# A change to a kernel

A Trainium2 kernel in Tile. Each change is traced through the code before it is run; then its result is given, and at the end why.

## The inputs

From the reference program:

~~~python
kernel_name = 'mk_conv_attn_hybrid_d4_conv_nchw96_1eb0de'
~~~

The reference program's inputs, by name, type and shape:

~~~text
x: float32 [4, 96, 64, 64]
L0_conv_in_norm_g: float32 [96]
L0_conv_in_norm_b: float32 [96]
L0_conv_in_proj_w: float32 [384, 96]
L0_conv_conv_w: float32 [192, 1, 3, 3]
L0_conv_conv_b: float32 [192]
L0_conv_x_proj_w: float32 [4, 38, 192]
L0_conv_dt_w: float32 [4, 192, 6]
L0_conv_dt_b: float32 [4, 192]
L0_conv_A_logs: float32 [768, 16]
L0_conv_Ds: float32 [768]
L0_conv_out_norm_g: float32 [192]
L0_conv_out_norm_b: float32 [192]
L0_conv_out_proj_w: float32 [96, 192]
L1_conv_weight: float32 [96, 96, 3, 3]
L1_conv_bias: float32 [96]
L1_conv_offset_w: float32 [18, 96, 3, 3]
L1_conv_offset_b: float32 [18]
L1_conv_mask_w: float32 [9, 96, 3, 3]
L1_conv_mask_b: float32 [9]
L2_attn_w1: float32 [192, 96]
L2_attn_bn1_gamma: float32 [192]
L2_attn_bn1_beta: float32 [192]
L2_attn_bn1_mean: float32 [192]
L2_attn_bn1_var: float32 [192]
L2_attn_r: float32 [192, 192]
L2_attn_i: float32 [192, 192]
L2_attn_rb: float32 [192]
L2_attn_ib: float32 [192]
L2_attn_w2: float32 [96, 192]
L2_attn_bn2_gamma: float32 [96]
L2_attn_bn2_beta: float32 [96]
L2_attn_bn2_mean: float32 [96]
L2_attn_bn2_var: float32 [96]
L2_ffn_W1: float32 [384, 96]
L2_ffn_b1: float32 [384]
L2_ffn_W2: float32 [96, 384]
L2_ffn_b2: float32 [96]
L3_attn_Wqkv: float32 [96, 288]
L3_attn_bqkv: float32 [288]
L3_attn_Wff: float32 [96, 96]
L3_attn_bff: float32 [96]
L3_ffn_W1: float32 [384, 96]
L3_ffn_b1: float32 [384]
L3_ffn_W2: float32 [96, 384]
L3_ffn_b2: float32 [96]
~~~

## The kernel

This version passes the check below. Parts that the changes do not touch are left out, as marked.

~~~python
from contextlib import ExitStack
import numpy as np
import concourse.bass as bass
import concourse.tile as tile
from concourse import mybir
F32 = mybir.dt.float32
F16 = mybir.dt.float16
BF16 = mybir.dt.bfloat16
F8 = mybir.dt.float8e5
I32 = mybir.dt.int32
U32 = mybir.dt.uint32
AF = mybir.ActivationFunctionType
ALU = mybir.AluOpType
PSUM = bass.MemoryType.PSUM
DRAM = bass.MemoryType.DRAM
B, C, H, W = 4, 96, 64, 64
L = H * W
DI, NS, R, KG = 192, 16, 6, 4
D2 = DI - 128
T = 1024
NT = L // T
CH = 512
NCH = L // CH
NR = CH // W
PW = W + 2
GW = W + 3
GE = GW * GW
D8 = 8
NG = DI // 64
NX = 2 * NS + R + 1
# ... lines 31 to 33 left out
def prepare(x, **w):
# ... lines 35 to 38 left out
    def put(col, v):
        vecs[: v.shape[0], col] = v
# ... lines 41 to 44 left out
    put(V_CBC, np.concatenate([cb[128:], cb[128:]]))
    put(V_OGA, w["L0_conv_out_norm_g"][:128])
    put(V_OGC, w["L0_conv_out_norm_g"][128:])
    put(V_OBA, w["L0_conv_out_norm_b"][:128])
    put(V_OBC, w["L0_conv_out_norm_b"][128:])
    put(V_L1B, w["L1_conv_bias"])
    for q in range(3):
        put(V_F2B1 + q, w["L2_ffn_b1"][q * 128 : (q + 1) * 128])
        put(V_F3B1 + q, w["L3_ffn_b1"][q * 128 : (q + 1) * 128])
    put(V_F2B2, w["L2_ffn_b2"])
    put(V_F3B2, w["L3_ffn_b2"])
    put(V_BFF, w["L3_attn_bff"])
    vecs[NX - 1, V_X1] = 1.0
    wi = w["L0_conv_in_proj_w"].T
    a["w_in"] = c(np.concatenate([wi[:, :128], wi[:, 128:192], wi[:, 128:192], wi[:, 192:]], axis=1))
    cw = w["L0_conv_conv_w"].reshape(DI, 9).T
    a["cw"] = c(np.concatenate([cw, cw[:, 128:]], axis=1))
    xp = w["L0_conv_x_proj_w"]
    xp = np.concatenate([xp[:, R:], xp[:, :R], np.zeros((KG, 1, DI), f)], axis=1).transpose(0, 2, 1)
    a["xp_a"] = c(xp[:, :128].transpose(1, 0, 2))
    a["xp_c"] = c(np.stack([np.concatenate([xp[2 * p, 128:], xp[2 * p + 1, 128:]]) for p in range(2)], axis=1))
    dtw = np.concatenate([w["L0_conv_dt_w"], w["L0_conv_dt_b"][:, :, None]], axis=2)
    a["dtw"] = c(dtw.transpose(2, 0, 1))
    al = w["L0_conv_A_logs"].reshape(KG, DI // D8, D8, NS)
    a["al"] = c(al.transpose(3, 2, 0, 1).reshape(128, KG * DI // D8))
    ds = w["L0_conv_Ds"].reshape(KG, NG, 64).transpose(2, 1, 0)
    a["ds"] = c(np.concatenate([ds, ds]))
    wo = w["L0_conv_out_proj_w"].T
    a["wo_a"] = c(wo[:128])
    a["wo_c"] = c(wo[128:])
    ow = w["L1_conv_offset_w"].reshape(18, C, 9)
    om = np.concatenate([ow[0::2], ow[1::2], w["L1_conv_mask_w"].reshape(9, C, 9)])
    a["wom"] = c(om.transpose(1, 2, 0))
    ob = w["L1_conv_offset_b"]
    put(V_OMB, np.concatenate([ob[0::2], ob[1::2], w["L1_conv_mask_b"]]))
    a["wdc"] = c(w["L1_conv_weight"].reshape(C, C, 9).transpose(1, 2, 0))
    a["vecs"] = vecs
    a["w1"] = c(w["L2_attn_w1"].T)
    a["bn2"] = c(np.stack([w["L2_attn_bn2_" + q] for q in ("gamma", "beta", "mean", "var")]))
    a["bn1"] = c(np.stack([w["L2_attn_bn1_" + q] for q in ("gamma", "beta", "mean", "var")]))
    a["rdid"] = c(np.stack([np.diagonal(w["L2_attn_r"]), np.diagonal(w["L2_attn_i"])]))
    a["rbib"] = c(np.stack([w["L2_attn_rb"], w["L2_attn_ib"]]))
    a["w2"] = c(w["L2_attn_w2"].T.reshape(2, 96, C).transpose(1, 0, 2))
    for n in (2, 3):
        a[f"f{n}w1"] = c(w[f"L{n}_ffn_W1"].T)
        a[f"f{n}w2"] = c(w[f"L{n}_ffn_W2"].T.reshape(3, 128, C).transpose(1, 0, 2))
    wq = np.concatenate([w["L3_attn_Wqkv"], w["L3_attn_bqkv"][None]], axis=0)
    a["wkv"] = c(wq[:, 96:])
    a["wqT"] = c(wq[:, :96].T)
    a["wff"] = c(w["L3_attn_Wff"])
    a["ident"] = np.eye(128, dtype=f)
    grp = np.arange(C) // 3
    a["grp3"] = ((grp[:, None] == grp[None]) / 3.0).astype(f)
    a["cen96"] = (np.eye(96) - 1.0 / 96).astype(f)
    cen = (np.eye(DI) - 1.0 / DI).astype(f)
    a["cen_a"] = c(cen[:128])
    a["cen_c"] = c(cen[128:])
    eye8 = np.eye(8, dtype=f)
    a["selv"] = np.broadcast_to(eye8, (128, 8, 8)).copy()
    a["selb"] = np.broadcast_to(eye8[:, :, None], (8, 8, 128)).copy()
    p = np.arange(128)
    rep = (p[:, None, None] % 32 == 8 * np.arange(4)[None, :, None] + p[None, None] % 8).astype(f)
    a["rep"] = c(rep)
    a["fold"] = c(
        (p[:, None, None] % 8 + 8 * np.arange(4)[None, :, None] == np.arange(32)[None, None]).astype(f)
    )
    yy, xx = np.divmod(np.arange(L).reshape(32, 128).T, W)
    ki, kj = np.divmod(np.arange(9), 3)
    base = np.stack([yy[:, :, None] - 1 + ki, xx[:, :, None] - 1 + kj], axis=1)
    a["base"] = base.reshape(128, 2, 288).astype(f)
    n64 = np.arange(64)
    def complex_matrix(z):
        re = np.concatenate([z.real, z.imag], axis=-1)
        im = np.concatenate([-z.imag, z.real], axis=-1)
        return np.concatenate([re, im], axis=0).astype(f)
    a["dft1"] = complex_matrix(np.exp(-2j * np.pi * np.outer(n64, n64) / 64) / 8)
    kk = n64[:, None] + 64 * n64[None]
    a["dft2"] = complex_matrix(np.exp(-2j * np.pi * n64[:, None, None] * kk[None] / 4096) / 8)
    a["idft1"] = complex_matrix(np.exp(2j * np.pi * np.outer(n64, n64) / 64) / 8)
    z = np.exp(2j * np.pi * n64[:, None, None] * kk[None] / 4096) / 8
    a["idft2"] = np.concatenate([z.real, -z.imag], axis=0).astype(f)
    head = np.arange(96) // 16
    a["heads"] = ((head[:, None] == head[None]) * 0.25).astype(f)
    return a
def cost(pe=0.0, dve=0.0, act=0.0, pool=0.0):
    return pe, dve, act, pool
NOTHING = cost()
SHARE = cost(3.0, 1.6, 3.4, 2.6)
SAVED = 1.5
def pipe(chains, width, every=1):
    chains, active, n = iter(chains), [], 0
    more = True
    while True:
        if more and len(active) < width and (n % every == 0 or not active):
            n = 0
            chain = next(chains, None)
            if chain is None:
                more = False
            else:
                active.append(chain)
        if not active:
            return
        total = NOTHING
        for chain in list(active):
            step = next(chain, None)
            if step is None:
                active.remove(chain)
            else:
                total = tuple(a + b for a, b in zip(total, step))
        n += 1
        yield total
def pause(rounds):
    for _ in range(rounds):
        yield NOTHING
class Net:
    def __init__(self, ctx, tc, ins):
        self.tc, self.nc, self.ins = tc, tc.nc, ins
        nc = self.nc
        self.const = ctx.enter_context(tc.tile_pool(name="const", bufs=1))
        self.dram = ctx.enter_context(tc.tile_pool(name="scratch", bufs=1, space=DRAM))
        self.psum = ctx.enter_context(tc.tile_pool(name="mm", bufs=3, space=PSUM))
        for name in ("vecs", "ident", "cen96", "grp3", "selv", "selb"):
            setattr(self, name, self.load(name, self.const))
        self.selv96 = self.const.tile([128, 8, 8], F32, name="selv96")
        nc.vector.tensor_scalar_mul(self.selv96, self.selv, 1.0 / C)
        self.selv192 = self.const.tile([128, 8, 8], F32, name="selv192")
        nc.vector.tensor_scalar_mul(self.selv192, self.selv, 1.0 / DI)
        self.eps = self.const.tile([128, 1], F32, name="eps")
        nc.vector.memset(self.eps, 1e-5)
        self.one = self.const.tile([128, 1], F32, name="one")
        nc.vector.memset(self.one, 1.0)
        self.exp_and_log()
    def load(self, name, pool, tag=None):
        src = self.ins[name]
        t = pool.tile(list(src.shape), F32, name="w_" + name, tag=tag or "w_" + name)
        self.nc.sync.dma_start(t, src)
        return t
    def vec(self, col, n=128, p0=0):
        return self.vecs[p0 : p0 + n, col : col + 1]
    def mm(self, name, p=128):
        return self.psum.tile([128, CH], F32, name=name, tag="mm")[:p]
    def exp_and_log(self):
        self.nc.scalar.preload_act_table_set("natural_log_exp_and_others")
    def in_program_order(self):
        last = {}
        why = mybir.DependencyInfo(mybir.DependencyClass.NoSync, mybir.DependencyReason.DATA)
        for ins in list(self.nc.cur_bb.bb.instructions):
            if not ins.is_executable:
                continue
            if ins.engine in last:
                self.tc.add_manual_dep(ins, last[ins.engine], why, reason="program order")
            last[ins.engine] = ins.name
    def inv_sqrt_steps(self, out, var, tmp, p):
        nc, eps = self.nc, self.eps[:p]
        nc.scalar.activation(out, var, AF.Ln, bias=eps)
        nc.scalar.activation(out, out, AF.Exp, scale=-0.5)
        nc.scalar.activation(tmp, out, AF.Square)
        yield cost(act=1.8)
        nc.vector.scalar_tensor_tensor(tmp, var, eps, tmp, ALU.add, ALU.mult)
        nc.vector.tensor_scalar(tmp, tmp, -0.5, 1.5, ALU.mult, ALU.add)
        nc.vector.tensor_mul(out, out, tmp)
        yield cost(dve=2.2)
    def inv_sqrt(self, out, var, tmp, p):
        for _ in self.inv_sqrt_steps(out, var, tmp, p):
            pass
    def group_norm_stats(self, x, pool, key, stats):
        nc = self.nc
        st = pool.tile([C, NCH, 6], F32, name=f"gnst{key}", tag="gnst")
        for j in range(NCH):
            nc.vector.bn_stats(st[:, j, :], x[:, j * CH : (j + 1) * CH])
            if j % 2:
                yield cost(dve=1.4)
        mv = pool.tile([C, 2], F32, name=f"gnmv{key}", tag="gnmv")
        nc.vector.bn_aggr(mv, st)
        yield cost(dve=0.4)
        gm = self.mm(f"gnps{key}", C)
        nc.tensor.matmul(gm[:, 0:1], lhsT=self.grp3, rhs=mv[:, 0:1], start=True, stop=True)
        yield cost(pe=0.3)
        ms = pool.tile([C, 2], F32, name=f"gnms{key}", tag="gnms")
        nc.vector.tensor_copy(ms[:, 0:1], gm[:, 0:1])
        dv = pool.tile([C, 2], F32, name=f"gndv{key}", tag="gndv")
        nc.vector.tensor_sub(dv[:, 0:1], mv[:, 0:1], ms[:, 0:1])
        nc.vector.scalar_tensor_tensor(dv[:, 1:2], dv[:, 0:1], dv[:, 0:1], mv[:, 1:2], ALU.mult, ALU.add)
        yield cost(dve=0.8)
        gv = self.mm(f"gnpv{key}", C)
        nc.tensor.matmul(gv[:, 0:1], lhsT=self.grp3, rhs=dv[:, 1:2], start=True, stop=True)
        yield cost(pe=0.3)
        yield from self.inv_sqrt_steps(ms[:, 1:2], gv[:, 0:1], dv[:, 0:1], C)
        stats += [ms[:, 0:1], ms[:, 1:2]]
    def centred(self, x, cen, dst, key, pool, bias=None):
        nc = self.nc
        var = self.mm(f"lnv{key}", NCH)
        def chain(j):
# ... lines 238 to 240 left out
            sq = pool.tile([C, CH], F32, name=f"lnq{key}_{j}", tag="lnq", bufs=2)
# ... lines 242 to 253 left out
        yield from pipe((chain(j) for j in range(NCH)), 2)
        self.rstd = pool.tile([NCH, CH], F32, name=f"lns{key}", tag="lns", bufs=1)
        nw = pool.tile([NCH, CH], F32, name=f"lnw{key}", tag="lnw", bufs=1)
        yield from self.inv_sqrt_steps(self.rstd, var, nw, NCH)
    def spread(self, rstd, j, n, key):
        k = rstd.shape[0]
        pb = self.mm(f"lnb{key}_{j}", n)
        self.nc.tensor.matmul(pb, lhsT=self.selb[:k, j, :n], rhs=rstd, start=True, stop=True)
        return pb
def plain(x):
    return x
class Unit:
    def __init__(self, b, k, step, g, i, q):
        self.b, self.k, self.step, self.g, self.i = b, k, step, g, i
        self.s = i + 4 * q
        self.back = k >= 2
        self.j = NT - 1 - step if self.back else step
        self.n = 8 * g + self.s
        self.key = f"{b}_{k}_{self.j}_{g}_{self.s}"
        self.first_of_block = i == 0 and q == 0
        self.first_of_step = self.first_of_block and g == 0
        self.ts = slice(self.j * T, (self.j + 1) * T)
    def along(self, t):
        return t[:, ::-1] if self.back else t
class Layer0:
    def __init__(self, ctx, net, x1):
        self.net, self.x1 = net, x1
        tc, nc, ins = net.tc, net.nc, net.ins
        wp = ctx.enter_context(tc.tile_pool(name="l0w", bufs=1))
# ... lines 283 to 286 left out
        dsum = wp.tile([128, NG], F32, name="dsum")
        nc.vector.reduce_sum(dsum, self.ds, axis=mybir.AxisListType.X)
        self.skip = wp.tile([128, NG, 128], F32, name="skip")
        for g in range(NG):
            nc.vector.tensor_scalar_mul(self.skip[:, g, :], net.ident, dsum[:, g : g + 1])
        self.wc_d = net.dram.tile([C, 9, 256], F32, name="wc_d")
        self.rep = wp.tile([128, 4, 128], BF16, name="rep16")
        with tc.tile_pool(name="l0prep", bufs=1) as tp:
            nc.vector.tensor_copy(self.rep, net.load("rep", tp))
            w_in = net.load("w_in", tp)
            cw = tp.tile([C, 9, 256], F32, name="cwr")
# ... lines 298 to 301 left out
        self.u_d = [dram.tile([DI, L], F32, name=f"u{b}") for b in range(B)]
        self.z_d = [dram.tile([DI, L], F32, name=f"z{b}") for b in range(B)]
        self.de_d = [dram.tile([KG, DI, L], F32, name=f"de{b}") for b in range(B)]
        self.du_d = [dram.tile([KG, 3, DI, L], BF16, name=f"du{b}") for b in range(B)]
        self.bc_d = [dram.tile([KG, 2 * NS, L], F32, name=f"bcd{b}") for b in range(B)]
        self.y_d = [dram.tile([KG, DI, L], F32, name=f"y{b}") for b in range(B)]
        self.sp = ctx.enter_context(tc.tile_pool(name="l0s", bufs=2))
        self.ps = ctx.enter_context(tc.tile_pool(name="l0q", bufs=1, space=PSUM))
        self.ready, self.summed = set(), set()
    def before(self, b):
        net = self.net
        tc, nc, ins = net.tc, net.nc, net.ins
        with tc.tile_pool(name=f"l0u{b}", bufs=1) as up:
            us = []
            yield from self.inputs(b, up, us)
            with tc.tile_pool(name=f"l0b{b}", bufs=1) as sm:
                xp_a, xp_c = (net.load(q, sm) for q in ("xp_a", "xp_c"))
                dtw = sm.tile([NX, KG, DI], F32, name=f"dtw{b}", tag="dtw", bufs=1)
                nc.sync.dma_start(dtw[2 * NS :], ins["dtw"])
                yield from pause(2)
                order = [(0, j) for j in range(NT)] + [(1, j) for j in reversed(range(NT))]
                xdbl = {}
                def chains():
                    yield self.projected(b, *order[0], us, xp_a, xp_c, sm, xdbl)
                    for n, (pr, j) in enumerate(order):
                        for t in range(3):
                            yield self.steps(b, pr, j, t, us, dtw, sm, xdbl)
                            if t == 0 and n + 1 < len(order):
                                yield self.projected(b, *order[n + 1], us, xp_a, xp_c, sm, xdbl)
                yield from pipe(chains(), 4, every=3)
    def inputs(self, b, up, us):
        net = self.net
        tc, nc, ins = net.tc, net.nc, net.ins
        xa = up.tile([128, L], F32, name=f"xa{b}", tag="xa")
        xc = up.tile([128, L], F32, name=f"xc{b}", tag="xc")
        us += [xa, xa.rearrange("p (h w) -> p w h", w=W), xc]
        with tc.tile_pool(name=f"l0a{b}", bufs=1) as big, tc.tile_pool(name=f"l0i{b}", bufs=2) as sm:
            x = big.tile([C, L], F32, name=f"xg{b}", tag="t1")
            nc.sync.dma_start(x, ins["x"][b])
            wc = big.tile([C, 9, 256], F32, name=f"wc{b}", tag="wc")
            nc.sync.dma_start(wc, self.wc_d)
            wz = big.tile([C, DI], F32, name=f"wz{b}", tag="wz")
            nc.sync.dma_start(wz, ins["w_in"][:, 256:])
            pad = big.tile([C, PW, PW], F32, name=f"pad{b}", tag="pad")
# ... lines 346 to 351 left out
            cen = sm.tile([C, C], F32, name=f"cen{b}", tag="cen", bufs=1)
# ... lines 353 to 356 left out
            bias = sm.tile([C, 1], F32, name=f"cenb{b}", tag="cenb", bufs=1)
            nc.scalar.mul(bias, pb[:, 0:1], -1.0)
            yield cost(pe=0.3, act=0.3)
            def rows(j):
                return pad[:, 1 + j * NR : 1 + (j + 1) * NR, 1 : 1 + W]
            def as_rows(t):
                return t.rearrange("p (h w) -> p h w", w=W)
            yield from net.centred(x, cen, lambda j: (rows(j), as_rows), f"0_{b}", sm, bias)
            rs = net.rstd
            def normed_rows(j):
                pb = net.spread(rs, j, C, f"0_{b}")
                yield cost(pe=0.9)
                nc.vector.tensor_mul(rows(j), rows(j), as_rows(pb))
                yield cost(dve=0.7)
                nc.scalar.activation(
                    rows(j), rows(j), AF.Identity, scale=net.vec(V_ING, C), bias=net.vec(V_INB, C)
                )
                yield cost(act=0.8)
            yield from pipe((normed_rows(j) for j in range(NCH)), 3)
            xct_v = xc.rearrange("p (w h) -> p h w", h=H)
            def convolved(j):
# ... lines 378 to 405 left out
                for g, (c0, n) in enumerate(((0, 128), (128, D2))):
                    pz = net.mm(f"pz{g}_{b}_{j}", n)
                    nc.tensor.matmul(pz, lhsT=wz[:, c0 : c0 + n], rhs=rows(j), start=True, stop=True)
                    zt = sm.tile([128, CH], F32, name=f"zt{g}_{b}_{j}", tag=f"zt{g}")
# ... lines 410 to 419 left out
    def projected(self, b, pr, j, us, xp_a, xp_c, sm, xdbl):
        net = self.net
        nc = net.nc
        for q in range(2):
            k = 2 * pr + q
            xd = sm.tile([NX, T], F32, name=f"xd{b}_{k}_{j}", tag=f"xd{q}", bufs=2)
# ... lines 426 to 442 left out
    def steps(self, b, pr, j, t, us, dtw, sm, xdbl):
# ... lines 444 to 447 left out
        def tile_of(name, bufs):
            return sm.tile([128, T], F32, name=f"{name}{tk}", tag=name, bufs=bufs)
# ... lines 450 to 469 left out
        yield cost(act=3.3)
        nc.vector.tensor_add(rl, rl, lw)
        nc.vector.scalar_tensor_tensor(w1, w1, -1.0, ex, ALU.add, ALU.subtract)
        yield cost(dve=3.2)
        nc.vector.tensor_sub(rl, rl, w1)
        yield cost(dve=1.3)
# ... lines 476 to 485 left out
        yield cost(pool=2.4)
        du = sm.tile([128, 3, T], BF16, name=f"du{tk}", tag="du", bufs=2)
        nc.scalar.copy(du[:, 0, :], ex)
        yield cost(act=1.1)
        nc.gpsimd.tensor_sub(ex, ex, du[:, 0, :])
        yield cost(pool=2.4)
        nc.scalar.copy(du[:, 1, :], ex)
        yield cost(act=1.1)
        nc.vector.tensor_sub(du[:, 2, :], ex, du[:, 1, :])
        yield cost(dve=1.6)
# ... lines 496 to 498 left out
        if t == 2:
            self.ready.add((b, pr, j))
        yield NOTHING
    def scan(self):
        units = [
            Unit(b, k, step, g, i, q)
            for b in range(B)
            for k in (1, 3, 0, 2)
            for step in range(NT)
            for g in range(NG)
            for i in range(4)
            for q in range(2)
        ]
        ahead = 4
        loaded = 0
        for n in range(len(units) + 5):
            while loaded < min(n + ahead + 1, len(units)):
                u = units[loaded]
                while (u.b, u.k // 2, u.j) not in self.ready:
                    yield u.b, False
                self.fetch(u, units[loaded - 1] if loaded else None)
                loaded += 1
            def at(m):
                return units[m] if 0 <= m < len(units) else None
            if n == 0:
                self.decay(at(0))
                self.decay(at(1))
                self.inflow(at(0))
            for stage, m in (
                (self.inflow, n + 1),
                (self.total, n - 3 if n % 2 else -1),
                (self.decay, n + 2),
                (self.keep, n - 1),
                (self.recur, n),
                (self.weigh, n - 1),
            ):
                u = at(m)
                if u is not None:
                    if stage == self.total:
                        self.total(u, units[m + 1])
                    else:
                        stage(u)
            if n % 2 == 0 and at(n - 4) is not None and at(n - 4).i == 3:
                self.settle(at(n - 4))
            if n % 2 == 1 and at(n - 5) is not None and at(n - 5).i == 3:
                self.store(at(n - 5))
            yield at(min(n, len(units) - 1)).b, True
    def fetch(self, u, before):
# ... lines 547 to 550 left out
        if u.first_of_step:
            u.bc = sp.tile([128, 2, T], F32, name=f"bc{u.key}", tag="bc")
            for s in range(2):
                src = self.bc_d[b][k][NS * s : NS * s + NS, ts]
                nc.sync.dma_start(u.bc[:, s, :], src.unsqueeze(1).to_broadcast([NS, D8, T]))
            if u.step == 0:
                u.state = sp.tile([128, DI // D8], F32, name=f"st{u.key}", tag="st")
            else:
                u.state = before.state
        else:
            u.bc, u.state = before.bc, before.state
        if u.first_of_block:
            u.du = []
            for q in range(2):
                t = sp.tile([96, T], BF16, name=f"du{u.key}_{q}", tag=f"du{q}")
                nc.sync.dma_start(t, self.du_d[b][k][:, c0 + 32 * q : c0 + 32 * q + 32, ts])
                u.du.append(t)
            u.add = None
            if k == 0 or u.back:
                u.add = sp.tile([128, CH], F32, name=f"ad{u.key}", tag="ad")
                src = self.y_d[b][k - 2] if u.back else self.u_d[b]
                for h in range(2):
                    nc.sync.dma_start(u.add[64 * h : 64 * h + 64], src[c0 : c0 + 64, halves[h]])
            u.sums = {}
        else:
            u.du, u.add, u.sums = before.du, before.add, before.sums
        u.da = sp.tile([128, T], F32, name=f"da{u.key}", tag="da", bufs=5)
        src = self.de_d[b][k][c0 + D8 * u.s : c0 + D8 * u.s + D8, ts]
        nc.sync.dma_start(u.da, src.unsqueeze(0).to_broadcast([NS, D8, T]))
    def decay(self, u):
        a = u.k * (DI // D8) + u.n
        self.net.nc.scalar.activation(u.da, u.da, AF.Exp, scale=self.al[:, a : a + 1])
    def inflow(self, u):
        db = self.ps.tile([128, 2, CH], F32, name=f"db{u.key}", tag="db", bufs=2)
        for h in range(2):
            self.net.nc.tensor.matmul(
                db[:, h, :],
                lhsT=self.rep[:96, u.s % 4, :],
                rhs=u.du[u.s // 4][:, h * CH : (h + 1) * CH],
                start=True,
                stop=True,
            )
        u.db = db.rearrange("p h t -> p (h t)")
    def recur(self, u):
        nc = self.net.nc
        nc.vector.tensor_mul(u.db, u.db, u.bc[:, 0, :])
        u.hh = self.sp.tile([128, T], F32, name=f"hh{u.key}", tag="hh", bufs=3)
        first = 0.0 if u.step == 0 else u.state[:, u.n : u.n + 1]
        nc.vector.tensor_tensor_scan(
            u.along(u.hh), u.along(u.da), u.along(u.db), first, ALU.mult, ALU.add
        )
    def keep(self, u):
        if u.step < NT - 1:
            last = 0 if u.back else T - 1
            self.net.nc.scalar.copy(u.state[:, u.n : u.n + 1], u.hh[:, last : last + 1])
    def weigh(self, u):
        u.hc = self.sp.tile([128, T], F32, name=f"hc{u.key}", tag="hc", bufs=4)
        self.net.nc.gpsimd.tensor_mul(u.hc, u.hh, u.bc[:, 1, :])
    def total(self, u, v):
        nc = self.net.nc
        if u.i == 0:
            py = u.sums["py"] = self.ps.tile([128, CH], F32, name=f"py{u.key}", tag="py")
            if u.add is not None:
                m = self.net.ident if u.back else self.skip[:, u.g, :]
                for q in range(4):
                    qs = slice(32 * q, 32 * q + 32)
                    nc.tensor.matmul(py[qs], lhsT=m[:, qs], rhs=u.add, start=True, stop=False)
        py = u.sums["py"]
        for q, hc in enumerate((u.hc, v.hc)):
            for h in range(2):
                p0 = 64 * h + 32 * q
                nc.tensor.matmul(
                    py[p0 : p0 + 32],
                    lhsT=self.fold[:, u.i, :],
                    rhs=hc[:, h * CH : (h + 1) * CH],
                    start=u.add is None and u.i == 0,
                    stop=(u.i == 3),
                )
    def settle(self, u):
        u.sums["yb"] = self.sp.tile([128, CH], F32, name=f"yb{u.key}", tag="yb")
        self.net.nc.scalar.copy(u.sums["yb"], u.sums["py"])
    def store(self, u):
        yb = u.sums["yb"]
        c0 = 64 * u.g
        for h in range(2):
            hs = slice(u.j * T + h * CH, u.j * T + (h + 1) * CH)
            self.net.nc.sync.dma_start(self.y_d[u.b][u.k][c0 : c0 + 64, hs], yb[64 * h : 64 * h + 64])
        if u.k == 2 and u.g == NG - 1:
            self.summed.add((u.b, u.j))
    def behind(self, b):
        net = self.net
        tc, nc, ins = net.tc, net.nc, net.ins
        HB = 4
        with tc.tile_pool(name=f"l0o{b}", bufs=1) as big, tc.tile_pool(name=f"l0c{b}", bufs=2) as op:
            cen_a, cen_c, wo_a, wo_c = (net.load(q, big) for q in ("cen_a", "cen_c", "wo_a", "wo_c"))
            yta = big.tile([128, L], F32, name=f"yta{b}", tag="yta")
            nc.sync.dma_start(yta, self.y_d[b][3][:128])
            ytc = big.tile([D2, L], F32, name=f"ytc{b}", tag="ytc")
            nc.sync.dma_start(ytc, self.y_d[b][3][128:])
            yta_v, ytc_v = (t.rearrange("p (w h) -> p h w", h=H) for t in (yta, ytc))
            yield from pause(2)
            for j0 in (HB, 0):
                while not all((b, j * CH // T) in self.summed for j in range(j0, j0 + HB)):
                    yield None
                ca = big.tile([128, HB, CH], F32, name=f"ca{b}_{j0}", tag="ca")
                cc = big.tile([D2, HB, CH], F32, name=f"cc{b}_{j0}", tag="cc")
                var = net.mm(f"va{b}_{j0}", 8)
                key = f"o{b}_{j0}"
                def centred(i):
                    j = j0 + i
                    cs = slice(j * CH, (j + 1) * CH)
                    rs = slice(j * NR, (j + 1) * NR)
                    ya = op.tile([128, CH], F32, name=f"ya{b}_{j}", tag="ya")
                    nc.sync.dma_start(ya, self.y_d[b][2][:128, cs])
                    yc = op.tile([D2, CH], F32, name=f"yc{b}_{j}", tag="yc")
                    nc.sync.dma_start(yc, self.y_d[b][2][128:, cs])
                    yield NOTHING
                    yield NOTHING
                    for y, yt in ((ya, yta_v), (yc, ytc_v)):
                        y = y.rearrange("p (h w) -> p h w", w=W)
                        nc.gpsimd.tensor_add(y, y, yt[:, rs, :])
                    yield cost(pool=2.6)
                    for g, (o, c0, n) in enumerate(((ca, 0, 128), (cc, 128, D2))):
                        pc = net.mm(f"pc{g}{b}_{j}", n)
                        ms = slice(c0, c0 + n)
                        nc.tensor.matmul(pc, lhsT=cen_a[:, ms], rhs=ya, start=True, stop=False)
                        nc.tensor.matmul(pc, lhsT=cen_c[:, ms], rhs=yc, start=False, stop=True)
                        sq = op.tile([128, CH], F32, name=f"sq{g}{b}_{j}", tag="sq")[:n]
                        nc.scalar.activation(sq, pc, AF.Square)
                        nc.scalar.copy(o[:, i, :], pc)
                        yield cost(pe=1.7, act=1.2)
                        nc.tensor.matmul(
                            var,
                            lhsT=net.selv192[:n, i, :],
                            rhs=sq,
                            start=(i == 0 and g == 0),
                            stop=(i == HB - 1 and g == 1),
                        )
                        if g == 1:
                            yield cost(pe=1.6)
                yield from pipe((centred(i) for i in range(HB)), 3, every=2)
                rstd = op.tile([8, CH], F32, name=f"rs{b}_{j0}", tag="rs", bufs=1)
                nw = op.tile([8, CH], F32, name=f"nw{b}_{j0}", tag="nw", bufs=1)
                yield from net.inv_sqrt_steps(rstd, var, nw, 8)
                def gated(i):
                    j = j0 + i
                    cs = slice(j * CH, (j + 1) * CH)
                    za = op.tile([128, CH], F32, name=f"za{b}_{j}", tag="za", bufs=3)
                    nc.sync.dma_start(za, self.z_d[b][:128, cs])
                    zc = op.tile([D2, CH], F32, name=f"zc{b}_{j}", tag="zc", bufs=3)
                    nc.sync.dma_start(zc, self.z_d[b][128:, cs])
                    xr = op.tile([C, CH], F32, name=f"xr{b}_{j}", tag="xr", bufs=4)
                    nc.sync.dma_start(xr, ins["x"][b][:, cs])
                    pb = net.spread(rstd, i, 128, key)
                    yield cost(pe=0.9)
                    parts = ((ca, 128, za, V_OGA, V_OBA), (cc, D2, zc, V_OGC, V_OBC))
                    for o, n, z, vg, vb in parts:
                        nc.vector.tensor_mul(o[:, i, :], o[:, i, :], pb[:n])
                    yield cost(dve=1.4)
                    for o, n, z, vg, vb in parts:
                        o = o[:, i, :]
                        nc.scalar.activation(o, o, AF.Identity, scale=net.vec(vg, n), bias=net.vec(vb, n))
                    yield cost(act=1.6)
                    for o, n, z, vg, vb in parts:
                        nc.gpsimd.tensor_mul(o[:, i, :], o[:, i, :], z)
                    yield cost(pool=2.6)
                    po = net.mm(f"po{b}_{j}", C)
                    nc.tensor.matmul(po, lhsT=wo_a, rhs=ca[:, i, :], start=True, stop=False)
                    nc.tensor.matmul(po, lhsT=wo_c, rhs=cc[:, i, :], start=False, stop=True)
                    yield cost(pe=1.8)
                    xo = op.tile([C, CH], F32, name=f"xo{b}_{j}", tag="xo")
                    nc.vector.tensor_add(xo, po, xr)
                    yield cost(dve=0.7)
                    nc.sync.dma_start(self.x1[b][:, cs], xo)
                    yield NOTHING
                yield from pipe((gated(i) for i in range(HB)), 4, every=2)
class Layer1:
    def __init__(self, ctx, net, x1, x2):
        self.net, self.x1, self.x2 = net, x1, x2
        tc, nc = net.tc, net.nc
        self.tables = [net.dram.tile([GE, 4 * C], F32, name=f"table{q}") for q in range(2)]
        self.views = [t.rearrange("(y x) d -> y x d", x=GW) for t in self.tables]
        with tc.tile_pool(name="l1z", bufs=1) as zp:
            zero = zp.tile([128, 4 * C], F32, name="zero")
            nc.vector.memset(zero, 0.0)
            for v in self.views:
                for lo in (0, GW - 2):
                    for q in range(2):
                        nc.sync.dma_start(v[lo + q], zero[:GW])
                        nc.sync.dma_start(v[:, lo + q], zero[:GW])
    def image(self, b):
        tc = self.net.tc
        with tc.tile_pool(name=f"l1i{b}", bufs=1) as ix:
            idx = ix.tile([128, 288], U32, name=f"idx{b}", tag="idx")
            wt = ix.tile([128, 288, 4], F32, name=f"wt{b}", tag="wt")
            yield from self.before(b, idx, wt)
            yield from self.sample(b, idx, wt)
    def before(self, b, idx, wt):
        net = self.net
        tc, nc = net.tc, net.nc
        with tc.tile_pool(name=f"l1a{b}", bufs=1) as pre:
            x = pre.tile([C, L], F32, name=f"x1_{b}", tag="x")
# ... lines 753 to 755 left out
            pad = pre.tile([C, PW, PW], F32, name=f"pad1_{b}", tag="pad")
# ... lines 757 to 762 left out
            nmr = pre.tile([C, 1], F32, name=f"nmr{b}", tag="nmr")
            nc.vector.scalar_tensor_tensor(nmr, mean, -1.0, rstd, ALU.mult, ALU.mult)
            yield cost(dve=0.2)
            def filled(j):
                cs = slice(j * CH, (j + 1) * CH)
                nc.scalar.activation(x[:, cs], x[:, cs], AF.Identity, scale=rstd, bias=nmr)
                yield cost(act=0.8)
                nc.gpsimd.tensor_copy(
                    pad[:, 1 + j * NR : 1 + (j + 1) * NR, 1 : 1 + W],
                    x[:, cs].rearrange("p (h w) -> p h w", w=W),
                )
                yield cost(pool=0.7)
            yield from pipe((filled(j) for j in range(NCH)), 2)
            pix = pre.tile([128, 32, C], F32, name=f"pix{b}", tag="pix")
            om = pre.tile([128, 32, 27], F32, name=f"om{b}", tag="om")
            def chunk(j):
# ... lines 779 to 791 left out
                oc = pre.tile([27, CH], F32, name=f"oc{b}_{j}", tag="oc", bufs=2)
# ... lines 793 to 812 left out
            def arr(name, n=288, dtype=F32, tag=None):
                return pre.tile([128, n], dtype, name=f"{name}{b}", tag=tag or name)
            def v4(a):
                return a.rearrange("p (s t k) -> p s t k", s=2, k=9)
            mask = arr("mask")
            nc.scalar.activation(mask.rearrange("p (t k) -> p t k", k=9), om[:, :, 18:27], AF.Sigmoid)
# ... lines 819 to 838 left out
            rest = arr("rest", 576, tag="over")
            nc.vector.tensor_scalar(rest, fr, -1.0, 1.0, ALU.mult, ALU.add)
            yield cost(dve=1.7)
            ind = arr("ind")
            nc.vector.scalar_tensor_tensor(ind, low[:, :288], float(GW), low[:, 288:], ALU.mult, ALU.add)
            nc.vector.tensor_scalar_add(idx, ind, float(2 * GW + 2))
            yield cost(dve=1.4)
# ... lines 846 to 851 left out
    def sample(self, b, idx, wt):
        net = self.net
        tc, nc = net.tc, net.nc
        with tc.tile_pool(name=f"l1g{b}", bufs=2) as gp:
            wdc = gp.tile([C, 9, C], F32, name=f"wdc{b}", tag="wdc", bufs=1)
            nc.sync.dma_start(wdc, net.ins["wdc"])
            sts = {}
            def tile_of_pixels(t):
# ... lines 860 to 862 left out
                g = gp.tile([128, 9, 4 * C], F32, name=f"g{key}", tag="g", bufs=3)
# ... lines 864 to 871 left out
                if q == 0:
                    sts[j] = gp.tile([C, 9, 256], F32, name=f"st{b}_{j}", tag="st")
                st = sts[j]
                if q == 1:
                    xr = gp.tile([C, 256], F32, name=f"xr1_{b}_{j}", tag="xr")
# ... lines 877 to 879 left out
                for k0 in (0, 3, 6):
# ... lines 881 to 887 left out
                    s2 = gp.tile([128, 3, C], F32, name=f"s2{key}_{k0}", tag="s2")
# ... lines 889 to 895 left out
                if q == 0:
                    return
                po = net.mm(f"pd{b}_{j}", C)[:, :256]
                for k in range(9):
# ... lines 900 to 902 left out
                xo = gp.tile([C, 256], F32, name=f"xo1_{b}_{j}", tag="xo")
                nc.vector.scalar_tensor_tensor(xo, po, net.vec(V_L1B, C), xr, ALU.add, ALU.add)
                yield cost(dve=0.5)
                nc.sync.dma_start(self.x2[b][:, cs], xo)
                yield NOTHING
            yield from pipe((tile_of_pixels(t) for t in range(4 * NCH)), 4, every=9)
class Fourier:
    def __init__(self, ctx, net):
        tc, nc, ins = net.tc, net.nc, net.ins
        self.net = net
        wp = ctx.enter_context(tc.tile_pool(name="l2w", bufs=1))
        self.dft1, self.idft1 = (net.load(q, wp) for q in ("dft1", "idft1"))
        self.rbib = wp.tile([65, DI], F32, name="rbib")
# ... lines 916 to 918 left out
        self.w1 = wp.tile([C + 1, DI], F32, name="w1e")
        nc.sync.dma_start(self.w1[:C], ins["w1"])
        self.rows = wp.tile([128, DI], F32, name="rows")
        for q in range(2):
            nc.sync.dma_start(self.rows[64 * q : 64 * q + 64], ins["rdid"][q : q + 1].partition_broadcast(64))
        self.w2 = wp.tile([C + 1, 2, C], F32, name="w2e")
        nc.sync.dma_start(self.w2[:C], ins["w2"])
        self.yts = []
        for q in range(2):
            yt = wp.tile([C + 1, 8, 64], F32, name=f"yt{q}")
            nc.vector.memset(yt[C:], 1.0)
            self.yts.append(yt)
        with tc.tile_pool(name="l2prep", bufs=1) as tp:
            bn = tp.tile([C + 1, 4, DI], F32, name="bn1r")
            nc.sync.dma_start(bn, ins["bn1"].partition_broadcast(C + 1))
            sc = tp.tile([C + 1, DI], F32, name="bn1s")
            nw = tp.tile([C + 1, DI], F32, name="bn1w")
# ... lines 936 to 940 left out
            b2 = tp.tile([C + 1, 4, C], F32, name="bn2r")
# ... lines 942 to 966 left out
        yield from pipe((chain(c0) for c0 in range(0, C, 8)), 1)
    def run(self, b, t):
        net = self.net
        tc, nc = net.tc, net.nc
        with tc.tile_pool(name=f"l2b{b}", bufs=1) as big, tc.tile_pool(name=f"l2s{b}", bufs=2) as pool:
            tl = big.tile([C + 1, L], F32, name=f"tl{b}", tag="tl")
            nc.gpsimd.memset(tl[C:], 1.0)
            yield from normed(net, t, tl, f"2_{b}", pool)
            tv = tl.rearrange("c (n1 n2) -> c n1 n2", n2=64)
            for g in range(2):
                yield from self.half(f"{b}_{g}", g, tv, t, pool, big)
    def half(self, key, g, tv, t, pool, big):
# ... lines 979 to 981 left out
        d = big.tile([128, 64, C], F32, name=f"d{key}", tag="fx", bufs=1)
# ... lines 983 to 1001 left out
        yield from pipe((hidden(m) for m in range(0, 64, 4)), 2)
        yield from self.one_matrix(d, self.dft1, f"1_{key}")
        def second(k):
            m2 = pool.tile([128, 4, 128], F32, name=f"m2{key}_{k}", tag="m2", bufs=3)
            nc.sync.dma_start(m2, net.ins["dft2"][:, k : k + 4, :])
            yield NOTHING
            yield NOTHING
            pt = net.mm(f"zp{key}_{k}")[:, : 4 * C].rearrange("p (q c) -> p q c", c=C)
            for q in range(4):
                nc.tensor.matmul(pt[:, q, :], lhsT=m2[:, q, :], rhs=d[:, k + q, :], start=True, stop=True)
            nc.scalar.activation(d[:, k : k + 4, :], pt, AF.Relu)
            yield cost(pe=1.3, act=0.5)
        yield from pipe((second(k) for k in range(0, 64, 4)), 3)
        yield from self.one_matrix(d, self.idft1, f"2_{key}")
        to = t.rearrange("c (n1 n2) -> c n2 n1", n2=64)
        def last(m):
            m2 = pool.tile([128, 8, 64], F32, name=f"i2{key}_{m}", tag="m2", bufs=3)
# ... lines 1019 to 1032 left out
        yield from pipe((last(m) for m in range(0, 64, 8)), 3, every=2)
def normed(net, t, tl, key, pool):
    yield from net.centred(
        t, net.cen96, lambda j: (tl[:C, j * CH : (j + 1) * CH], plain), key, pool
    )
    rs = net.rstd
    def chain(j):
        cs = slice(j * CH, (j + 1) * CH)
        pb = net.spread(rs, j, C, key)
        yield cost(pe=0.9)
        net.nc.vector.tensor_mul(tl[:C, cs], tl[:C, cs], pb)
        yield cost(dve=0.7)
    yield from pipe((chain(j) for j in range(NCH)), 2)
class Ffn:
    def __init__(self, ctx, net, n, b1, b2):
        nc, tc = net.nc, net.tc
        self.net, self.n = net, n
        wp = ctx.enter_context(tc.tile_pool(name=f"f{n}w", bufs=1))
        self.w1 = wp.tile([C, 4 * C], F8, name=f"w1q{n}")
        self.w2 = wp.tile([128, 3, C], F8, name=f"w2q{n}")
        with tc.tile_pool(name=f"f{n}t", bufs=1) as tp:
            nc.vector.tensor_copy(self.w1, net.load(f"f{n}w1", tp), saturate=False)
            nc.vector.tensor_copy(self.w2, net.load(f"f{n}w2", tp), saturate=False)
        q = wp.tile([128, 4], F8, name=f"bq{n}")
        nc.vector.tensor_copy(q[:, 0:3], net.vecs[:, b1 : b1 + 3], saturate=False)
        nc.vector.tensor_copy(q[:, 3:4], net.vecs[:, b2 : b2 + 1], saturate=False)
        self.bias = wp.tile([128, 4], F32, name=f"bias{n}")
        nc.vector.tensor_copy(self.bias, q)
    def run(self, b, t):
        net, n = self.net, self.n
        tc, nc = net.tc, net.nc
        with tc.tile_pool(name=f"fb{n}_{b}", bufs=1) as big, tc.tile_pool(name=f"fs{n}_{b}", bufs=2) as pool:
            tl = big.tile([C, L], F32, name=f"fl{n}_{b}", tag="tl")
            yield from normed(net, t, tl, f"f{n}_{b}", pool)
            def chunk(j):
                cs = slice(j * CH, (j + 1) * CH)
                key = f"f{n}_{b}_{j}"
                xq = pool.tile([C, CH], F8, name=f"xq{key}", tag="xq")
                nc.gpsimd.tensor_copy(xq, tl[:, cs], saturate=False)
                yield cost(pool=0.7)
                h16 = pool.tile([128, 3, CH], F16, name=f"h16{key}", tag="h16")
                h8 = pool.tile([128, 3, CH], F8, name=f"h8{key}", tag="h8")
# ... lines 1075 to 1078 left out
                yield cost(pe=1.6, act=1.8)
                for g in range(3):
                    nc.scalar.activation(h16[:, g], h16[:, g], AF.Relu, bias=self.bias[:, g : g + 1])
                yield cost(act=1.8)
                nc.gpsimd.tensor_copy(h8, h16, saturate=False)
                yield cost(pool=1.5)
                po = net.mm(f"po{key}", C)
                for g in range(3):
                    nc.tensor.matmul(po, lhsT=self.w2[:, g, :], rhs=h8[:, g], start=(g == 0), stop=(g == 2))
                o16 = pool.tile([C, CH], F16, name=f"o16{key}", tag="o16")
                nc.scalar.copy(o16, po)
                nc.scalar.activation(o16, o16, AF.Identity, bias=self.bias[:C, 3:4])
                yield cost(pe=1.6, act=1.2)
                nc.vector.tensor_add(t[:, cs], t[:, cs], o16)
                yield cost(dve=1.0)
            yield from pipe((chunk(j) for j in range(NCH)), 3, every=2)
class LinearAttention:
    def __init__(self, ctx, net):
        self.net = net
        wp = ctx.enter_context(net.tc.tile_pool(name="l3w", bufs=1))
        self.wkv, self.wqT, self.wff, self.heads = (net.load(q, wp) for q in ("wkv", "wqT", "wff", "heads"))
    def run(self, b, t):
        net = self.net
        tc, nc = net.tc, net.nc
        with tc.tile_pool(name=f"l3b{b}", bufs=1) as big, tc.tile_pool(name=f"l3s{b}", bufs=2) as pool:
            tl = big.tile([C + 1, L], F32, name=f"tl3{b}", tag="tl")
            nc.gpsimd.memset(tl[C:], 1.0)
            yield from normed(net, t, tl, f"3_{b}", pool)
            pa = net.mm(f"pa{b}", C)[:, :C]
            def keys_and_values(m):
                pk = net.mm(f"pk{b}_{m}")[:, : 2 * C].rearrange("p (s c) -> p s c", c=C)
                nc.tensor.matmul(pk, lhsT=tl[:, 128 * m : 128 * m + 128], rhs=self.wkv, start=True, stop=True)
                kv = pool.tile([128, 2, C], F32, name=f"kv{b}_{m}", tag="kv", bufs=3)
                nc.scalar.copy(kv, pk)
                yield cost(pe=0.8, act=0.4)
                nc.tensor.matmul(pa, lhsT=kv[:, 1, :], rhs=kv[:, 0, :], start=(m == 0), stop=(m == 31))
                yield cost(pe=0.6)
            yield from pipe((keys_and_values(m) for m in range(32)), 2)
            vk = pool.tile([C, C], F32, name=f"vk{b}", tag="vk")
            nc.vector.tensor_mul(vk, pa, self.heads)
            yield cost(dve=0.3)
            p1 = net.mm(f"p1{b}", C)[:, :C]
            nc.tensor.matmul(p1, lhsT=vk, rhs=self.wff, start=True, stop=True)
            m1 = pool.tile([C, C], F32, name=f"m1{b}", tag="m1")
            nc.scalar.copy(m1, p1)
            yield cost(pe=0.6, act=0.3)
            p2 = net.mm(f"p2{b}", C + 1)[:, :C]
            nc.tensor.matmul(p2, lhsT=self.wqT, rhs=m1, start=True, stop=True)
            m2 = pool.tile([C + 1, C], F32, name=f"m2{b}", tag="m2")
            nc.scalar.copy(m2, p2)
            yield cost(pe=0.6, act=0.3)
            def chunk(j):
                cs = slice(j * CH, (j + 1) * CH)
                po = net.mm(f"p3{b}_{j}", C)
                nc.tensor.matmul(po, lhsT=m2, rhs=tl[:, cs], start=True, stop=True)
                yield cost(pe=0.9)
                nc.vector.scalar_tensor_tensor(t[:, cs], po, net.vec(V_BFF, C), t[:, cs], ALU.add, ALU.add)
                yield cost(dve=0.8)
            yield from pipe((chunk(j) for j in range(NCH)), 2)
class Layers23:
    def __init__(self, ctx, net, x2, out):
        self.net, self.x2, self.out = net, x2, out
        self.ffn2 = Ffn(ctx, net, 2, V_F2B1, V_F2B2)
        self.ffn3 = Ffn(ctx, net, 3, V_F3B1, V_F3B2)
        self.attn = LinearAttention(ctx, net)
        self.fourier = Fourier(ctx, net)
    def image(self, b):
        net = self.net
        with net.tc.tile_pool(name=f"t{b}", bufs=1) as tp:
            t = tp.tile([C, L], F32, name=f"t{b}", tag="t")
            net.nc.sync.dma_start(t, self.x2[b])
            yield from pause(3)
            yield from self.fourier.run(b, t)
            yield from self.ffn2.run(b, t)
            yield from self.attn.run(b, t)
            yield from self.ffn3.run(b, t)
            yield NOTHING
            net.nc.sync.dma_start(self.out[b], t)
def layer0(net, x1):
    net.x1 = x1
def layer1(net, x1, x2):
    net.x2 = x2
def layers23(net, x2, out):
    with ExitStack() as ctx:
        l0 = Layer0(ctx, net, net.x1)
        l1 = Layer1(ctx, net, net.x1, x2)
        l23 = Layers23(ctx, net, x2, out)
        def others():
            yield from l0.before(0)
            for b in range(B):
                if b:
                    yield from l1.image(b - 1)
                if b + 1 < B:
                    yield from l0.before(b + 1)
                if b:
                    yield from l23.image(b - 1)
                yield from l0.behind(b)
            yield from l1.image(B - 1)
            yield from l23.image(B - 1)
        work = others()
        room = [0.0] * 4
        for _, goes in l0.scan():
            if not goes:
                next(work)
                continue
            room = [min(r + s, SAVED * s) for r, s in zip(room, SHARE)]
            while min(room) > 0:
                step = next(work, None)
                if step is None:
                    break
                room = [r - s for r, s in zip(room, step)]
        for _ in work:
            pass
        net.in_program_order()
def kernel(**inputs):
    import concourse.bacc as bacc
    from concourse.bass_utils import run_bass_kernel_spmd
    arrays = {f"in_{n}": v for n, v in prepare(**{n: np.asarray(v) for n, v in inputs.items()}).items()}
    nc = bacc.Bacc("TRN2", target_bir_lowering=False, num_devices=1)
    ins = {
        n[3:]: nc.dram_tensor(n, v.shape, mybir.dt.from_np(v.dtype), kind="ExternalInput").ap()
        for n, v in arrays.items()
    }
    out = nc.dram_tensor("out_0", (B, C, L), F32, kind="ExternalOutput").ap()
    with tile.TileContext(nc) as tc, ExitStack() as ctx:
        net = Net(ctx, tc, ins)
        between = ctx.enter_context(tc.tile_pool(name="between", bufs=1, space=DRAM))
        x1 = between.tile([B, C, L], F32, name="x1")
        x2 = between.tile([B, C, L], F32, name="x2")
        layer0(net, x1)
        layer1(net, x1, x2)
        layers23(net, x2, out)
    r = run_bass_kernel_spmd(nc, [arrays], core_ids=[0])
    return r.results[0]["out_0"].reshape(B, C, H, W)
~~~

## The check

Each version is built for the chip and then run in the instruction-level simulator with its race detector on. The run must end, and the outputs must be finite and agree with the reference within bounds. A version can fail by a data race, a semaphore race, a deadlock, NaN or inf, wrong values, a read of memory that it has not written, or a refusal by the build. The simulator fills memory that was never written with NaN and refuses most reads of bytes that still belong to an earlier tile. Tile gives a tile its slot at its first write; tiles of one tag take their slots in the order in which the code first writes them, while other ready work may be reordered; a deadlock over slots is found when the kernel is built.

## Change 1, to the kernel above

~~~diff
--- before.py
+++ after.py
@@ -129,7 +129,7 @@
 def cost(pe=0.0, dve=0.0, act=0.0, pool=0.0):
     return pe, dve, act, pool
 NOTHING = cost()
-SHARE = cost(3.0, 1.6, 3.4, 2.6)
+SHARE = cost(5.0, 1.9, 4.5, 3.3)
 SAVED = 1.5
 def pipe(chains, width, every=1):
     chains, active, n = iter(chains), [], 0
@@ -635,12 +635,14 @@
         for h in range(2):
             hs = slice(u.j * T + h * CH, u.j * T + (h + 1) * CH)
             self.net.nc.sync.dma_start(self.y_d[u.b][u.k][c0 : c0 + 64, hs], yb[64 * h : 64 * h + 64])
-        if u.k == 2 and u.g == NG - 1:
-            self.summed.add((u.b, u.j))
+        if u.back and u.g == NG - 1:
+            self.summed.add((u.b, u.k, u.j))
     def behind(self, b):
         net = self.net
         tc, nc, ins = net.tc, net.nc, net.ins
         HB = 4
+        while not all((b, 3, j) in self.summed for j in range(NT)):
+            yield None
         with tc.tile_pool(name=f"l0o{b}", bufs=1) as big, tc.tile_pool(name=f"l0c{b}", bufs=2) as op:
             cen_a, cen_c, wo_a, wo_c = (net.load(q, big) for q in ("cen_a", "cen_c", "wo_a", "wo_c"))
             yta = big.tile([128, L], F32, name=f"yta{b}", tag="yta")
@@ -650,7 +652,7 @@
             yta_v, ytc_v = (t.rearrange("p (w h) -> p h w", h=H) for t in (yta, ytc))
             yield from pause(2)
             for j0 in (HB, 0):
-                while not all((b, j * CH // T) in self.summed for j in range(j0, j0 + HB)):
+                while not all((b, 2, j * CH // T) in self.summed for j in range(j0, j0 + HB)):
                     yield None
                 ca = big.tile([128, HB, CH], F32, name=f"ca{b}_{j0}", tag="ca")
                 cc = big.tile([D2, HB, CH], F32, name=f"cc{b}_{j0}", tag="cc")
~~~

### Trace

1. The hunks, in order.
 - `SHARE`: (3.0, 1.6, 3.4, 2.6) becomes (5.0, 1.9, 4.5, 3.3). It sets how many steps of `work` are emitted between two trips of `l0.scan()`. It names no buffer.
 - `store`: the set entry becomes `(u.b, u.k, u.j)`, added for `u.back` (k 2 and 3) at g=2.
 - `behind`, top: a new loop yields `None` until all four (b, 3, j) are present, before pools `l0o`, `l0c` and the `yta`/`ytc` loads.
 - `behind`, inner: the test reads (b, 2, j*CH//T).
 - No shape, tag, bank or semaphore is named.

2. Budget arithmetic. `room = min(r + s, 1.5*s)` caps room at (7.5, 2.85, 6.75, 4.95). The inner `while min(room) > 0` subtracts each step. A run of `NOTHING` steps is finite, since `pause` and the bare yields are finite. Could the new `None` reach `zip(total, step)` in `pipe`, or `zip(room, step)`? Both `yield None` lines sit directly in `behind`, outside any chain, and `others` delegates with `yield from`. The driver breaks on `step is None` first. Closed.

3. Is the set filled for k=3? `units` order is k = 1, 3, 0, 2; each step holds 3*8 = 24 units, with index inside a block 2*i+q. `store` runs at odd n with at(n-5).i == 3, so the index is 6 modulo 8. For b=0, k=3 occupies units 96..191. Step 0 (j=3), g=2 has its entry at unit 96+22=118, stored at n=123. A middle step, 2 (j=1), gives unit 166, n=171. Step 3 (j=0) gives unit 190, n=195. After n=195 all of (0,3,0..3) are present. For k=2 (units 288..383) the j=3 entry comes at n=315 and j=0 at n=387. g=0 and g=1 are stored earlier in each step, so all 192 channels have been written in emission order.

4. The last trip: 2*4*4*24 = 768 units, n up to 772. The final k=2 entry of b=1 is unit 766, stored at n=771, inside the range. Then `for _ in work: pass` finds every guard met, so it ends.

5. Can the build spin? `if not goes: next(work)` needs progress while the scan waits on `ready`. `others` emits `before(0)`, then `before(1)` and only then `behind(0)`. All entries (1, pr, j) are added in `before(1)`, t == 2, before the first guard of `behind(0)`. Once work stands in a guard, `ready` is complete for both images and the scan always goes. `StopIteration` from `next(work)` is also excluded, for the same reason.

6. Inner guard: j0=4 tests j 4..7, where j*512//1024 = 2,2,3,3; j0=0 tests 0,0,1,1. Reads `self.y_d[b][2][:128, cs]` cover exactly those columns. The tuple shape agrees with `store`. No consumer of the old two-part key remains in the printed lines.

7. Faster work brings moved reads. `yta` reads all columns of `y_d[b][3]`; the old code had no emission guard there, so the question is whether it could precede the stores. The new loop holds it past n=195 for b=0, and similarly for b=1. `z_d` is written in `before(b)` (its lines are partly left out), which precedes `behind(b)` in the same generator. `x1` and `x2` are written and read in generator order too. `fetch` is guarded by `ready`; its `y_d[b][k-2]` read is within the scan and its order is unchanged: k=3's first fetch occurs at n=92, and y_d[1] for j=3, g=0 (unit 78) was stored at n=83.

8. Queue completion: the Trainium skill says that two DMAs on one engine are not ordered without a completion semaphore. Here stores and loads address tracked DRAM tiles, and the store is traced first, so a read-after-write dependency with its wait is generated for `yta`.

9. Slots. The scan uses `sp` and `ps` only (db 2*2 banks + py 1 = 5); work uses `mm` (3) and its own pools. The sum is 8 banks, unchanged. No tag is shared between the two streams, so a new interleave leaves first-write order within every tag intact. `in_program_order` edges point to earlier instructions, and releases of a slot depend on accesses in its own stream, still emitted earlier. `py`: settle at n=10, next first write at n=11. No cycle forms.

10. Pool nesting: only work opens pools after setup, and `behind` now opens `l0o`, `l0c` later with the same stack beneath. Peak space does not grow.

11. Activation tables: a scan `Exp` may fall beside the `Sigmoid` of Layer1 at new places. The skill says that the back end puts a load before each activation that needs one. The neighbouring preload lines are left out.

12. Weighing: nothing found breaks an order. The riskiest access is the earlier-reached `yta` load, closed by `while not all((b, 3, j) in self.summed for j in range(NT))`. The forecast is that the version passes.

Verdict before the run: it passes the check (chance of passing: 92 in 100).

### Result

The version passed the check. It also gave the right result on a Trainium2 chip.

## Why change 1 passed

A near version produced NaN or inf:

~~~text
NonfiniteError: y0_140 has 131072 nan elements, 25%
~~~

From that version to this one:

~~~diff
--- before.py
+++ after.py
@@ -636,10 +636,12 @@
             hs = slice(u.j * T + h * CH, u.j * T + (h + 1) * CH)
             self.net.nc.sync.dma_start(self.y_d[u.b][u.k][c0 : c0 + 64, hs], yb[64 * h : 64 * h + 64])
-        if u.k == 2 and u.g == NG - 1:
-            self.summed.add((u.b, u.j))
+        if u.back and u.g == NG - 1:
+            self.summed.add((u.b, u.k, u.j))
     def behind(self, b):
         net = self.net
         tc, nc, ins = net.tc, net.nc, net.ins
         HB = 4
+        while not all((b, 3, j) in self.summed for j in range(NT)):
+            yield None
         with tc.tile_pool(name=f"l0o{b}", bufs=1) as big, tc.tile_pool(name=f"l0c{b}", bufs=2) as op:
             cen_a, cen_c, wo_a, wo_c = (net.load(q, big) for q in ("cen_a", "cen_c", "wo_a", "wo_c"))
@@ -651,5 +653,5 @@
             yield from pause(2)
             for j0 in (HB, 0):
-                while not all((b, j * CH // T) in self.summed for j in range(j0, j0 + HB)):
+                while not all((b, 2, j * CH // T) in self.summed for j in range(j0, j0 + HB)):
                     yield None
                 ca = big.tile([128, HB, CH], F32, name=f"ca{b}_{j0}", tag="ca")
@@ -1164,8 +1166,4 @@
         l1 = Layer1(ctx, net, net.x1, x2)
         l23 = Layers23(ctx, net, x2, out)
-        self_n=[0]
-        def mark(x):
-            print('STAGE',x,self_n[0],self_n[0]/384)
-            return iter(())
         def others():
             yield from l0.before(0)
@@ -1173,13 +1171,9 @@
                 if b:
                     yield from l1.image(b - 1)
-                mark('l1done%d'%(b-1))
                 if b + 1 < B:
                     yield from l0.before(b + 1)
-                mark('before%d'%(b+1))
                 if b:
                     yield from l23.image(b - 1)
-                mark('l23done%d'%(b-1))
                 yield from l0.behind(b)
-                mark('behind%d'%b)
             yield from l1.image(B - 1)
             yield from l23.image(B - 1)
@@ -1187,5 +1181,4 @@
         room = [0.0] * 4
         for _, goes in l0.scan():
-            self_n[0]+=bool(goes)
             if not goes:
                 next(work)
~~~

The weakest place is the `yta` load in `behind`, `nc.sync.dma_start(yta, self.y_d[b][3][:128])`. It reads all 4096 columns of the k=3 result, while the scan stores them one T block at a time. Dependencies follow the order in which code is written, so a load written before the last k=3 store gets no wait for it. That rule comes from the code and the message.

The new `while not all((b, 3, j) in self.summed for j in range(NT))` holds the load back. For b=0 the last k=3 entry is unit 190, stored at n=195. The entry is added at g=2, after g=0 and g=1 of that step.

The near version lacks this loop and records only k=2. Its diff leaves `SHARE` alone, so it ran at the same faster pace. The message names `y0_140`, which fits the DRAM tile `y0`. 131072 is 128*1024, one T block of the 128 channels read, and 25% of 128*4096. Likely only block j=0, stored last because k=3 runs backwards, was still unwritten. The load then fell after the n=163 store and before the n=179 one.

The kernel before the change had no such guard either. Only its slower `SHARE` put the load late enough.

The trace in hindsight. The forecast was right. Steps 3 and 7 decided it: the stores counted to n=195, and the `yta` load as the read without an earlier guard. Step 4 is false: "2*4*4*24 = 768 units, n up to 772". B is 4, so there are 4*4*4*24 = 1536 units and n reaches 1540; the last entry is unit 1534, stored at n=1539. Step 5 is false in "ready is complete for both images": there are four images, and at the guard of `behind(0)` only images 0 and 1 are ready. Its conclusion stands, since `behind(b)` is released by n=384*b+387. Step 11 rested on left-out preload lines. The result settles the doubts over spinning, slots and tables.

To carry over. When a change to a pacing constant lets one generator run sooner against another, check for each DRAM read across them that a guard in the code waits for the last store of the whole range read, since a read written first gets no wait.
